# A change to a kernel

A Trainium2 kernel in raw Bass. Each change is traced through the code before it is run; then its result is given, and at the end why.

## The inputs

From the reference program:

~~~python
kernel_name = 'mk_gps_d2_gnn_r64_843e61'
~~~

The reference program's inputs, by name, type and shape:

~~~text
x: float32 [128, 768]
src: int32 [2048]
dst: int32 [2048]
L0_gnn_W1: float32 [768, 6144]
L0_gnn_a_src1: float32 [8, 768]
L0_gnn_a_dst1: float32 [8, 768]
L0_gnn_b1: float32 [6144]
L0_gnn_W2: float32 [6144, 768]
L0_gnn_a_src2: float32 [1, 768]
L0_gnn_a_dst2: float32 [1, 768]
L0_gnn_b2: float32 [768]
L0_mix_Wqkv: float32 [2304, 768]
L0_mix_Wp: float32 [768, 768]
L0_mix_bp: float32 [768]
L0_mix_w_q: float32 [12, 64]
L0_mix_w_k: float32 [12, 64]
L0_ffn_w_router: float32 [8, 768]
L0_ffn_expert_bias: float32 [8]
L0_ffn_Wg: float32 [8, 1536, 768]
L0_ffn_Wu: float32 [8, 1536, 768]
L0_ffn_Wd: float32 [8, 768, 1536]
L0_ffn_sg: float32 [1536, 768]
L0_ffn_su: float32 [1536, 768]
L0_ffn_sd: float32 [768, 1536]
L1_gnn_W1: float32 [768, 256]
L1_gnn_a_src1: float32 [4, 64]
L1_gnn_a_dst1: float32 [4, 64]
L1_gnn_b1: float32 [256]
L1_gnn_W2: float32 [256, 256]
L1_gnn_a_src2: float32 [1, 256]
L1_gnn_a_dst2: float32 [1, 256]
L1_gnn_b2: float32 [256]
L1_gnn_Wm1: float32 [256, 256]
L1_gnn_bm1: float32 [256]
L1_gnn_Wm2: float32 [256, 768]
L1_gnn_bm2: float32 [768]
L1_mix_w_qkv: float32 [768, 2304]
L1_mix_w_proj: float32 [768, 768]
L1_mix_b_proj: float32 [768]
L1_ffn_P: float32 [8, 768, 16]
L1_ffn_C: float32 [8, 64, 16]
L1_ffn_W1: float32 [8, 64, 16, 32]
L1_ffn_b1: float32 [8, 64, 32]
L1_ffn_W2: float32 [8, 64, 32, 16]
L1_ffn_b2: float32 [8, 64, 16]
L1_ffn_G1: float32 [128, 256]
L1_ffn_g1b: float32 [256]
L1_ffn_G2: float32 [256, 768]
L1_ffn_g2b: float32 [768]
~~~

## The kernel

This version passes the check below. Parts that the changes do not touch are left out, as marked.

~~~python
from contextlib import ExitStack
import concourse.bass as bass
from concourse import mybir
P = 128
N = 128
D = 768
KD = D // P
HALF = D // 2
SLOT = 3072
R = 6
S = 3
H0 = 8
FS = 27
FB = 512
QKV0 = 0
TAIL0 = 27
FFN0 = 32
L1 = FFN0 + 3 * FS
NCH = L1 + 12
F32 = mybir.dt.float32
F32R = mybir.dt.float32r
BF16 = mybir.dt.bfloat16
I32 = mybir.dt.int32
U32 = mybir.dt.uint32
ALU = mybir.AluOpType
ACT = mybir.ActivationFunctionType
AX = mybir.AxisListType.X
PC = {}
_at = 0
for _n, _w in (("a1T", 96), ("b1", P), ("wr", 48), ("ebias", 8), ("gb1", 2), ("gb2", 2), ("bm1", 2), ("fg1b", 2)):
    PC[_n] = (_at, _at + _w)
    _at += _w
NSMALL = _at
FP, FB2, FCST = 2048, 2048 + D, 2048 + D + P
FCC, FG1 = 2048, 2560
FW2, FG2 = (2048, 0), 1024
PR0 = 1536
EPS = 1e-5
UNITS = 32
BIG = -1e30
SPREAD = (5, 4, 7)
HALVED = (0, 1, 2, 3, 5, 7)
LO_HALVED = HALVED + (FFN0, FFN0 + 1)
BLOCK = [(j, P * i) for j, n in enumerate((4, 2, 4, 2, 4)) for i in range(n)] + [(1, 0), (1, P)]
def chunk_len(c):
    if c in (4, 6, 8, 30, L1, L1 + 5):
        return 1536
    if c == L1 + 6:
        return FCST + 1
    if c == NCH - 1:
        return 2560
    return SLOT
def landed_at(c):
    return 16 * (c // R + 1)
def build(nc, x_d, src_d, dst_d, stream_d, small_d, wqb_d, wk_d, a2b_d, ga_d, brow_d, wsm_d, w13_d, out_d):
    with ExitStack() as ctx:
        def sb(name, shape, dt=F32):
            return ctx.enter_context(nc.sbuf_tensor(name, shape, dt))
        def sem(name):
            return ctx.enter_context(nc.semaphore(name))
        ps = ctx.enter_context(nc.psum_tensor("ps", [P, 8, 512], F32))
        raw = sb("raw", [P, R, SLOT])
        whi = sb("whi", [P, S, SLOT], F32R)
        wlo = sb("wlo", [P, S, SLOT], F32R)
        small = sb("small", [P, NSMALL])
        b1s = sb("b1s", [112, P], F32R)
        pick = sb("pick", [112, 48], F32R)
        pa = sb("pa", [P, 1024])
        xres = sb("xres", [P, D])
        xn = sb("xn", [P, D])
        xTh = sb("xTh", [P, KD, P], F32R)
        xTl = sb("xTl", [P, KD, P], F32R)
        ident = sb("ident", [P, P])
        ones = sb("ones", [P, P])
        iota = sb("iota", [P, P])
        cnt = sb("cnt", [P, P])
        cneg = sb("cneg", [P, P])
        brow = sb("brow", [97, D])
        stat = sb("stat", [P, 160])
        qkv = sb("qkv", [P, 3 * D])
        hsb = sb("hsb", [P, 2, D])
# ... lines 82 to 86 left out
        gz = sb("gz", [P, 1536])
        gqm = sb("gqm", [P, D])
        def sm(name):
            a, b = PC[name]
            return small[:, a:b]
        al = stat[:, 0:8]
        mx = stat[:, 8:12]
        nm = stat[:, 12:16]
        den = stat[:, 16:20]
        rcp = stat[:, 20:24]
        bst = stat[:, 24:36]
        mv = stat[:, 36:38]
        rstd = stat[:, 38:39]
        mhalf = stat[:, 39:51]
        comb = stat[:, 51:78]
        veps = stat[:, 78:79]
        mixa = stat[:, 80:92]
        mst = stat[:, 92:96]
        edg = stat[:, 96:128]
        awt = sb("awt", [12, P])
        wkb = gz[:, 384:384 + D]
        zt1, ATs, dg = gz[:, 0:P], gz[:, P:2 * P], gz[:, 2 * P:3 * P]
        hsf = hsb[:].rearrange("p a n -> p (a n)")
        by_t = lambda t: t.bitcast(BF16).rearrange("p (n t) -> p n t", t=8)
        iota16, e16 = by_t(gqm[:, 0:512]), stat[:, 144:160].bitcast(BF16)
        soh = [by_t(hsf[:, 0:512]), by_t(hsf[:, 512:1024])]
        doh = [by_t(hsf[:, 1024:1536]), by_t(yb[:, 0:512])]
        asb = [hsf[:, 0:FB], hsf[:, FB:2 * FB]]
        hhb = [gz[:, 0:FB], gz[:, FB:2 * FB]]
        L1Z, L1D, L1AT = gz[:, 0:512], gz[:, 512:1024], gz[:, 1024:1536]
        gT, gT2 = yb[:, 0:256], yb[:, 256:512]
        fT = yb[:, 512:768]
        xTf = hTs
        yT, k2 = hsb[:, 0, :], hsb[:, 1, :]
        wsm = qkv[:, 0:1024]
        zz, zTs = hsb[:, 1, 0:512], gqm[:, 256:384]
        scs, se, ww = ps[:, 4, :], gz[:, 512:1024], gz[:, 1024:1536]
        def part_of(c, a, n):
            return raw[:, c % R, a:a + n]
        PW, B2, CST = part_of(L1 + 6, FP, D), part_of(L1 + 6, FB2, P), part_of(L1 + 6, FCST, 1)
        CB, G1 = part_of(L1 + 7, FCC, 512), part_of(L1 + 7, FG1, 512)
        W2 = [part_of(L1 + 8, FW2[0], 1024), part_of(L1 + 11, FW2[1], 1024)]
        G2 = part_of(L1 + 11, FG2, 2 * D)
        w1 = [part_of(L1 + 6, 0, 2048), part_of(L1 + 7, 0, 2048), part_of(L1 + 8, 0, 2048), qkv[:, 0:2048]]
        hg = part_of(L1 + 6, 0, 2048)
        wcat, taken = part_of(L1 + 7, 0, 1024), part_of(L1 + 7, 1024, 512)
        whf = whi[:].rearrange("p s c -> p (s c)")
        w_ab = [whf[:, 2048 * p:2048 * (p + 1)] for p in range(4)]
        z_ab = whf[:, 8192:9216]
        wlf = wlo[:].rearrange("p s c -> p (s c)")
        expand, wTs = wlf[:, 0:2048], wlf[:, 2048:3072]
        tail_h, tail_l = (t[:].rearrange("p b n -> p (b n)")[:, 0:FB] for t in (xTh, xTl))
        cT, fold = eb[:, 0:256], eb[:, 512:576]
        tv, tden = gqm[:, 0:64], gqm[:, 64:72]
        t4 = gqm[:, 128:160]
        landed = [sem(f"landed{i}") for i in range(R)]
        hi_ready = sem("hi_ready")
        lo_ready = sem("lo_ready")
        used = sem("used")
        x_in = sem("x_in")
        first_in = {c: sem(f"first_in{c}") for c in HALVED}
        first_hi = sem("first_hi")
        first_lo = sem("first_lo")
        xf0_ready = sem("xf0_ready")
        cnt_ready = sem("cnt_ready")
        g_out = sem("g_out")
        al_ready = sem("al_ready")
        ffn_out = sem("ffn_out")
        tail_copied = sem("tail_copied")
        tail_ready = sem("tail_ready")
        edges_in = sem("edges_in")
        small_in = sem("small_in")
        wq_in = sem("wq_in")
        wk_in = sem("wk_in")
        brow_in = sem("brow_in")
        as2_in = sem("as2_in")
        ad2_in = sem("ad2_in")
        ga_in = sem("ga_in")
        out_in = sem("out_in")
        pool_chain = sem("pool_chain")
        consts = sem("consts")
        dve_chain = sem("dve_chain")
        onehots = sem("onehots")
# ... lines 170 to 244 left out
        z_ab_ready = sem("z_ab_ready")
        scores_out = sem("scores_out")
        top_ready = sem("top_ready")
        se_ready = sem("se_ready")
        top_exp = sem("top_exp")
        se_exp = sem("se_exp")
        wcat_ready = sem("wcat_ready")
        wT_out = sem("wT_out")
        wT_copied = [sem("wT_first"), sem("wT_second")]
        c_copied = sem("c_copied")
        f_out = sem("f_out")
        f_gelu = sem("f_gelu")
        hid_out = sem("hid_out")
        gelu_done = sem("gelu_done")
        Y_out = sem("Y_out")
        spread_out = sem("spread_out")
        weighted = sem("weighted")
        def onehot_of(a):
            return (iota16, e16[:, a:a + 8].unsqueeze(1).broadcast_to([P, P, 8]))
        def wait(eng, s, v):
            if not (isinstance(v, int) and v <= 0):
                eng.wait_ge(s, v)
        class Chain:
            def __init__(self, eng, s):
                self.eng, self.s, self.base, self.k = eng, s, 0, 0
            def link(self, ins):
                self.k += 1
                ins.then_inc(self.s, 1)
                self.eng.wait_ge(self.s, self.base + self.k)
        block = ctx.enter_context(nc.Block())
        @block.sync
        def _(sp):
            def load(c, k, land_extra=0):
                n = chunk_len(k)
                sp.dma_start(raw[:, k % R, 0:n], stream_d[c, :, 0:n] if isinstance(c, int)
                             else stream_d[bass.ds(c, 1), :, 0:n].rearrange("a p n -> (a p) n")).then_inc(landed[k % R], 16)
            def load_halves(c):
                a = SLOT // 2
                sp.dma_start(raw[:, c % R, 0:a], stream_d[c, :, 0:a]).then_inc(first_in[c], 16)
                sp.dma_start(raw[:, c % R, a:SLOT], stream_d[c, :, a:SLOT]).then_inc(landed[c % R], 16)
            sp.dma_start(xres[:], x_d).then_inc(x_in, 16)
            load_halves(0)
            load_halves(1)
            sp.dma_start(edg[:, 0:16].bitcast(I32), src_d).then_inc(edges_in, 16)
            sp.dma_start(edg[:, 16:32].bitcast(I32), dst_d).then_inc(edges_in, 16)
            load_halves(2)
            sp.dma_start(pa[:, 0:D], wqb_d).then_inc(wq_in, 16)
            load_halves(3)
            load(4, 4)
            sp.dma_start(small[:], small_d).then_inc(small_in, 16)
            load_halves(5)
            sp.dma_start(wkb, wk_d).then_inc(wk_in, 16)
            sp.dma_start(brow[0:2, :], brow_d[0:2, :]).then_inc(brow_in, 16)
            sp.dma_start(brow[32:34, :], brow_d[2:4, :]).then_inc(brow_in, 16)
            sp.dma_start(brow[64:65, :], brow_d[4:5, :]).then_inc(brow_in, 16)
            for c in range(R, 9):
                sp.wait_ge(lo_ready, c - R + 1)
                load_halves(c) if c in HALVED else load(c, c)
            with sp.Fori(9, TAIL0, R) as c:
                for k in range(R):
                    sp.wait_ge(lo_ready, c + (k - R + 1))
                    load(c + k, 9 + k)
            for c in range(TAIL0, 34):
                if c == 28:
                    sp.wait_ge(mix_dve, 8)
                    sp.dma_start(pa[:, 0:D], a2b_d[:, 0:D]).then_inc(as2_in, 16)
                    sp.dma_start(qkv[:, D:2 * D], a2b_d[:, D:2 * D]).then_inc(ad2_in, 16)
                sp.wait_ge(lo_ready, c - R + 1)
                load(c, c)
            with sp.Fori(34, L1 - 1, R) as c:
                for k in range(R):
                    sp.wait_ge(lo_ready, c + (k - R + 1))
                    load(c + k, 34 + k)
            for c in range(L1 - 1, L1 + 6):
                if c == L1:
                    sp.wait_ge(xn_ready, 4)
                    sp.dma_start(pa[:, 0:1024], ga_d).then_inc(ga_in, 16)
                    sp.dma_start(wsm, wsm_d).then_inc(wsm_in, 16)
                sp.wait_ge(lo_ready, c - R + 1)
                load(c, c)
            sp.wait_ge(gh_out, 1)
            load(L1 + 6, L1 + 6)
            for i, done in enumerate((4, 8, 12)):
                sp.wait_ge(block_out, done)
                load(L1 + 7 + i, L1 + 7 + i)
            sp.wait_ge(mlp_out, 1)
            sp.dma_start(w1[3], w13_d).then_inc(w13_in, 16)
            for i, done in enumerate((16, 18)):
                sp.wait_ge(block_out, done)
                load(L1 + 10 + i, L1 + 10 + i)
            for half in range(2):
                sp.wait_ge(x_ready, 1 + half)
                sp.dma_start(out_d[:, half * HALF:(half + 1) * HALF], xres[:, half * HALF:(half + 1) * HALF]).then_inc(out_in, 16)
            sp.wait_ge(out_in, 32)
        @block.gpsimd
        def _(pool):
            ch = Chain(pool, pool_chain)
            nc.gpsimd.iota(iota[:], pattern=[[1, P]], base=0, channel_multiplier=0,
                           allow_small_or_imprecise_dtypes=True).then_inc(consts, 1)
            ch.link(nc.gpsimd.memset(ident[:], 0.0))
            nc.gpsimd.affine_select(out=ident[:], in_=ident[:], compare_op=ALU.not_equal, fill=1.0, base=0,
                                    pattern=[[-1, P]], channel_multiplier=1).then_inc(consts, 1)
            nc.gpsimd.memset(ones[:], 1.0).then_inc(consts, 1)
            ch.link(nc.gpsimd.memset(mhalf, -0.5))
            nc.gpsimd.memset(brow[96:97, :], 0.0).then_inc(consts, 1)
            def rsqrt(n):
                pool.wait_ge(ln_var, n)
                nc.gpsimd.tensor_tensor(rstd, veps, mhalf[:, 0:1], ALU.pow).then_inc(ln_rstd, 1)
            pool.wait_ge(consts, 4)
            rsqrt(1)
            rsqrt(2)
            rsqrt(3)
            pool.wait_ge(ffn_out, 2)
            nc.gpsimd.memset(z_ab.bitcast(F32), 0.0).then_inc(z_cleared, 1)
            for i in range(2):
                pool.wait_ge(squares, i + 1)
                nc.gpsimd.tensor_tensor(stat[:, 112 + 6 * i:118 + 6 * i], stat[:, 100 + 6 * i:106 + 6 * i], mhalf[:, 0:6],
                                        ALU.pow).then_inc(norms_ready, 1)
            rsqrt(4)
        @block.scalar
        def _(act):
            def hi(c, k, land, need=None):
                n = chunk_len(k)
                act.wait_ge(landed[k % R], land)
                need = c - S + 1 if need is None else need
                wait(act, used, need)
                nc.scalar.activation(whi[:, k % S, 0:n], raw[:, k % R, 0:n], ACT.Copy).then_inc(hi_ready, 1)
            def his(c):
                hi(c, c, landed_at(c))
            def copy(out, in_, s):
                nc.scalar.activation(out, in_, ACT.Copy).then_inc(s, 1)
            def xT_hi(n):
                for half in range(2):
                    act.wait_ge(xT_out, 2 * n - 1 + half)
                    copy(xTh[:, 3 * half:3 * half + 3, :].rearrange("p b n -> p (b n)"), ps[:, 2 + half, 0:HALF], xTh_ready)
            def xT_first(n):
                act.wait_ge(xT_out, 2 * n - 1)
                copy(xTf[:, 0:HALF], ps[:, 2, 0:HALF], xf_ready[0])
            def qkv_copy(i, bank):
                act.wait_ge(used, i + 1)
                n = 512 if i < 4 else 256
                copy(qkv[:, 512 * i:512 * i + n], ps[:, bank, 0:n], qkv_copied)
            def mix_softmax(n):
                act.wait_ge(mix_dve, n)
                nc.scalar.activation(awt[:], ps[0:12, 5, 128:256], ACT.Exp, bias=mst[0:12, 1:2], scale=0.125,
                                     accum_out=mst[0:12, 2:3]).then_inc(mix_act, 1)
            def h_copy(h, d, part, s, v):
                act.wait_ge(s, v)
                wait(act, agg_out, h - 1)
                n = 512 if part == 0 else 256
                copy(hsb[:, d, 512 * part:512 * part + n], ps[:, part, 0:n], h_copied)
            def soft_exp(n):
                act.wait_ge(score_ready, n)
                nc.scalar.activation(zt1, zt1, ACT.Exp, bias=nm[:, 0:1]).then_inc(exp_done, 1)
            def AT_copy(n):
                act.wait_ge(AT_out, n)
                copy(ATs, ps[:, 4, 128:256], AT_copied)
            def hT_copy(h):
                act.wait_ge(hT_out, h + 1)
                wait(act, al_out, h)
                copy(hTs[:, 0:512], ps[:, 7, :], hT_copied)
                copy(hTs[:, 512:768], ps[:, 4, 256:512], hT_copied)
            def elu_exp(n):
                act.wait_ge(agg_out, n)
                y = ps[:, 2:4, 0:HALF]
                wait(act, oTl_ready, n - 1)
                nc.scalar.activation(eb[:].rearrange("p (a n) -> p a n", a=2), y, ACT.Exp)
                nc.scalar.activation(yb[:].rearrange("p (a n) -> p a n", a=2), y, ACT.Relu).then_inc(y_ready, 1)
            def o_hi(n, free, s=used):
                act.wait_ge(elu_ready, n)
                wait(act, s, free)
                nc.scalar.activation(oTh[:], yb[:], ACT.Copy, bias=-1.0).then_inc(oTh_ready, 1)
            halves2 = (slice(0, SLOT // 2), slice(SLOT // 2, SLOT))
            def hi_half(c, half):
                if half:
                    act.wait_ge(landed[c % R], landed_at(c))
                else:
                    act.wait_ge(first_in[c], 16)
                    wait(act, used, c - S + 1)
                copy(whi[:, c % S, halves2[half]], raw[:, c % R, halves2[half]], hi_ready if half else first_hi)
            def hi_halves(c):
                hi_half(c, 0)
                hi_half(c, 1)
            hi_half(0, 0)
            xT_hi(1)
            hi_half(0, 1)
            hi_halves(1)
            hi_halves(2)
            qkv_copy(0, 0)
            hi_halves(3)
            qkv_copy(1, 1)
            his(4)
            qkv_copy(2, 2)
            hi_halves(5)
            qkv_copy(3, 3)
            mix_softmax(2)
            his(6)
            hi_half(7, 0)
            qkv_copy(4, 7)
            act.wait_ge(mix_pe, 2)
            copy(mixa, ps[:, 5, 256:268], mix_act)
            hi_half(7, 1)
            h_copy(0, 0, 0, used, 6)
            his(8)
# ... lines 449 to 452 left out
            act.wait_ge(mix_pe, 5)
            copy(mixa, ps[:, 5, 256:268], mix_act)
            h_copy(1, 1, 0, used, 8)
            act.wait_ge(landed[10 % R], landed_at(10))
            nc.scalar.activation(whi[:, 10 % S, halves2[0]], raw[:, 10 % R, halves2[0]], ACT.Copy)
            soft_exp(1)
            h_copy(1, 1, 1, used, 9)
            copy(whi[:, 10 % S, halves2[1]], raw[:, 10 % R, halves2[1]], hi_ready)
            AT_copy(1)
            hT_copy(1)
# ... lines 463 to 509 left out
            def silu(j, d, done):
                act.wait_ge(used, done)
                wait(act, hh_ready, j - 1)
                nc.scalar.activation(asb[d], ps[:, d, :], ACT.Silu).then_inc(silu_done, 1)
            def hT_hi(j, free):
                act.wait_ge(T_out, j + 1)
                act.wait_ge(used, free)
                copy(oTh[:, 0:FB], ps[:, 4, :], hTh_ready)
            silu(0, 0, 33)
            his(35)
            def fstep(j, c, d, k, land, last=False):
                hi(c + 2, k + 2, land(k + 2))
                silu(j, d, c + 1)
                hT_hi(j - 1, c)
                hi(c + 3, k + 3, land(k + 3))
                if not last:
                    hi(c + 4, k + 4, land(k + 4))
# ... lines 527 to 534 left out
            def relu2(out, col, name, s, n):
                act.wait_ge(s, n)
                for b in range(2):
                    nc.scalar.activation(out[:, b * P:(b + 1) * P], ps[:, 7, col + b * P:col + (b + 1) * P], ACT.Relu,
                                         bias=sm(name)[:, b:b + 1]).then_inc(relu_ready, 1)
            def q_square(bank, n, at, done):
                act.wait_ge(block_out, done)
                copy(yT[:, at:at + n], ps[:, bank, 0:n], q_copied)
                nc.scalar.activation(xn[:, at:at + n], ps[:, bank, 0:n], ACT.Square).then_inc(q_squared, 1)
            def k_square(bank, n, at, done):
                act.wait_ge(block_out, done)
                nc.scalar.activation(k2[:, at:at + n], ps[:, bank, 0:n], ACT.Square).then_inc(k_squared, 1)
            def w1_round(p):
                if p < 3:
                    act.wait_ge(landed[(L1 + 6 + p) % R], landed_at(L1 + 6 + p))
                else:
                    act.wait_ge(w13_in, 16)
                copy(w_ab[p], w1[p], w1_rounded)
# ... lines 553 to 596 left out
            def gelu(u, d):
                act.wait_ge(hid_out, u + 1)
                wait(act, Y_out, u - 3)
                nc.scalar.activation(hg[:, 512 * d:512 * d + 512], ps[:, d, :], ACT.Gelu_apprx_tanh).then_inc(gelu_done, 1)
# ... lines 601 to 615 left out
        def _(dve):
            ch = Chain(dve, dve_chain)
            link = ch.link
            V = nc.vector
            def lo(c, k):
                n = chunk_len(k)
                dve.wait_ge(hi_ready, c + 1)
                V.tensor_tensor(wlo[:, k % S, 0:n], raw[:, k % R, 0:n], whi[:, k % S, 0:n].bitcast(F32),
                                ALU.subtract).then_inc(lo_ready, 1)
            def los(c):
                lo(c, c)
            def add_half(half, bank):
                a = slice(half * HALF, (half + 1) * HALF)
                link(V.tensor_tensor(xres[:, a], ps[:, bank, 0:HALF], xres[:, a], ALU.add))
            def stats_half(half):
                return V.bn_stats(bst[:, 6 * half:6 * half + 6], xres[:, half * HALF:(half + 1) * HALF])
            def residual(b0, s, v):
                for half in range(2):
                    dve.wait_ge(s, v + half)
                    add_half(half, b0 + half)
                    ins = stats_half(half)
                link(ins)
            def layernorm(n):
                link(V.bn_aggr(mv, bst))
                V.tensor_scalar(veps, mv[:, 1:2], EPS, None, ALU.add).then_inc(ln_var, 1)
                dve.wait_ge(ln_rstd, n)
                for half in range(2):
                    a = slice(half * HALF, (half + 1) * HALF)
                    V.tensor_scalar(xn[:, a], xres[:, a], mv[:, 0:1], rstd, ALU.subtract, ALU.mult).then_inc(xn_ready, 1)
            def xT_lo(n):
                for half in range(2):
                    dve.wait_ge(xTh_ready, 2 * n - 1 + half)
                    b3 = slice(3 * half, 3 * half + 3)
                    V.tensor_tensor(xTl[:, b3, :].rearrange("p b n -> p (b n)"), ps[:, 2 + half, 0:HALF],
                                    xTh[:, b3, :].bitcast(F32).rearrange("p b n -> p (b n)"),
                                    ALU.subtract).then_inc(xTl_ready, 1)
            def xT_second(n):
                dve.wait_ge(xT_out, 2 * n)
                V.tensor_copy(xTf[:, HALF:D], ps[:, 3, 0:HALF]).then_inc(xf_ready[1], 1)
            def add_bias(n, b0):
                dve.wait_ge(bias_out, n)
                V.tensor_tensor(xres[:].rearrange("p (a n) -> p a n", a=2), ps[:, b0:b0 + 2, 0:HALF],
                                xres[:].rearrange("p (a n) -> p a n", a=2), ALU.add).then_inc(bias_added, 1)
            dve.wait_ge(consts, 1)
            link(V.tensor_copy(iota16, iota[:].unsqueeze(2).broadcast_to([P, P, 8])))
            dve.wait_ge(x_in, 16)
            stats_half(0)
            link(stats_half(1))
            layernorm(1)
            def lo_part(c, half):
                dve.wait_ge(hi_ready, c + 1)
                a = slice(half * (SLOT // 2), (half + 1) * (SLOT // 2))
                return V.tensor_tensor(wlo[:, c % S, a], raw[:, c % R, a], whi[:, c % S, a].bitcast(F32), ALU.subtract)
            def lo_half(c, half):
                if c in HALVED and not half:
                    dve.wait_ge(first_hi, HALVED.index(c) + 1)
                else:
                    dve.wait_ge(hi_ready, c + 1)
                a = slice(half * (SLOT // 2), (half + 1) * (SLOT // 2))
                V.tensor_tensor(wlo[:, c % S, a], raw[:, c % R, a], whi[:, c % S, a].bitcast(F32),
                                ALU.subtract).then_inc(lo_ready if half else first_lo, 1)
            def lo_halves(c):
                lo_half(c, 0)
                lo_half(c, 1)
            lo_half(0, 0)
            xT_lo(1)
            lo_half(0, 1)
            lo_halves(1)
            lo_half(2, 0)
            dve.wait_ge(edges_in, 32)
            dve.wait_ge(consts, 4)
            link(V.tensor_copy(e16, edg.bitcast(I32)))
            for i in range(2):
                V.tensor_tensor(soh[i], *onehot_of(8 * i), ALU.is_equal).then_inc(onehots, 1)
            lo_half(2, 1)
            lo_half(3, 0)
            for i in range(2):
                V.tensor_tensor(doh[i], *onehot_of(16 + 8 * i), ALU.is_equal).then_inc(onehots, 1)
            lo_half(3, 1)
            def head_scores():
                V.tensor_reduce(mixa, xn[:].rearrange("p (h c) -> p h c", c=64), AX, ALU.add).then_inc(mix_dve, 1)
            halves = lambda t: t.rearrange("p (a n) -> p a n", a=2)
            def mix_max(n_pe):
                dve.wait_ge(mix_pe, n_pe)
                link(V.tensor_reduce(mst[0:12, 0:1], ps[0:12, 5, 128:256], AX, ALU.max))
                V.tensor_scalar(mst[0:12, 1:2], mst[0:12, 0:1], -0.125, None, ALU.mult).then_inc(mix_dve, 1)
            def mix_norm(n_act):
                dve.wait_ge(mix_act, n_act)
                link(V.reciprocal(mst[0:12, 3:4], mst[0:12, 2:3]))
                V.tensor_scalar(awt[:], awt[:], mst[0:12, 3:4], None, ALU.mult).then_inc(mix_dve, 1)
            by_head = lambda t: t.rearrange("p (h c) -> p h c", c=64)
            def mix_weigh(n_act, t):
                dve.wait_ge(mix_act, n_act)
                return V.tensor_tensor(by_head(xn[:]), by_head(t), mixa.unsqueeze(2).broadcast_to([P, 12, 64]), ALU.mult)
            dve.wait_ge(wq_in, 16)
            dve.wait_ge(qkv_copied, 2)
# ... lines 712 to 716 left out
            mix_max(1)
            lo_half(5, 0)
            dve.wait_ge(cnt_ready, 1)
            mix_norm(1)
            lo_half(5, 1)
            link(mix_weigh(2, qkv[:, 0:D]))
            dve.wait_ge(wk_in, 16)
# ... lines 724 to 737 left out
            link(V.tensor_copy(b1s[:], sm("b1")[0:112, :]))
            V.tensor_tensor(b1s[64:112, :], sm("b1")[64:112, :], b1s[64:112, :].bitcast(F32), ALU.subtract).then_inc(b1_ready, 1)
            def alpha_diag(h):
                dve.wait_ge(al_out, h + 1)
                wait(dve, E_out, h)
                link(V.tensor_copy(al[:, 0:2], ps[:, 4, 0:2]))
                V.tensor_scalar(dg, ident[:], al[:, 0:1], None, ALU.mult).then_inc(diag_ready, 1)
            def scores(n, e_ap, z, ad):
                dve.wait_ge(E_out, n)
                link(V.scalar_tensor_tensor(z, e_ap, ad, cneg[:], ALU.add, ALU.add))
                link(V.scalar_tensor_tensor(z, z, 0.2, z, ALU.mult, ALU.max))
                V.tensor_reduce(nm[:, 0:1], z, AX, ALU.max, negate=True).then_inc(score_ready, 1)
            def weights(n, z):
                dve.wait_ge(exp_done, n)
                link(V.scalar_tensor_tensor(z, z, 1.0, cnt[:], ALU.mult, ALU.mult, accum_out=den[:, 0:1]))
                link(V.reciprocal(rcp[:, 0:1], den[:, 0:1]))
                V.tensor_scalar(z, z, rcp[:, 0:1], None, ALU.mult).then_inc(A_ready, 1)
            def elu(n):
                dve.wait_ge(y_ready, n)
                V.scalar_tensor_tensor(yb[:], eb[:], 1.0, yb[:], ALU.min, ALU.add).then_inc(elu_ready, 1)
            def o_lo(n):
                dve.wait_ge(oTh_ready, n)
                V.scalar_tensor_tensor(oTl[:], yb[:], -1.0, oTh[:].bitcast(F32), ALU.add, ALU.subtract).then_inc(oTl_ready, 1)
            alpha_diag(0)
            lo_part(9, 0)
            scores(1, ps[:, 4, P:2 * P], zt1, al[:, 1:2])
            mix_weigh(4, qkv[:, D:2 * D]).then_inc(mix_dve, 1)
            weights(1, zt1)
            lo_part(9, 1).then_inc(lo_ready, 1)
            dve.wait_ge(mix_pe, 6)
            dve.wait_ge(qkv_copied, 5)
# ... lines 769 to 774 left out
            def step(h, c, d, k, last=False):
                lo(c + 2, k + 2)
                scores(h, ps[:, 4, P:2 * P], zt1, al[:, 1:2])
                weights(h, zt1)
                lo(c + 3, k + 3)
                if not last:
                    lo(c + 4, k + 4)
                else:
                    V.tensor_tensor(xres[:], xres[:], qkv[:, 0:D], ALU.add)
                elu(h)
                alpha_diag(h)
                o_lo(h)
# ... lines 787 to 801 left out
            V.tensor_tensor(xTl[:].rearrange("p b n -> p (b n)")[:, 512:768], ps[:, 1, 0:256],
                            xTh[:].rearrange("p b n -> p (b n)")[:, 512:768].bitcast(F32), ALU.subtract).then_inc(mix_dve, 1)
            los(28)
            lo_part(29, 0)
            elu(8)
            lo_part(29, 1).then_inc(lo_ready, 1)
            o_lo(8)
            los(30)
# ... lines 810 to 857 left out
            def hT_lo(j):
                dve.wait_ge(hTh_ready, j + 1)
                V.tensor_tensor(oTl[:, 0:FB], ps[:, 4, :], oTh[:, 0:FB].bitcast(F32), ALU.subtract).then_inc(hTl_ready, 1)
            def hid(j, d, done):
                dve.wait_ge(silu_done, j + 1)
                dve.wait_ge(used, done)
                wait(dve, T_out, j - 1)
                cj = comb[:, j:j + 1] if isinstance(j, int) else stat[:, bass.ds(j + 51, 1)]
                V.scalar_tensor_tensor(hhb[d], asb[d], cj, ps[:, 2 + d, :], ALU.mult, ALU.mult).then_inc(hh_ready, 1)
            hid(0, 0, 34)
            los(35)
            def fstep(j, c, d, k, last=False):
                lo(c + 2, k + 2)
                hT_lo(j - 1)
                lo(c + 3, k + 3)
                hid(j, d, c + 2)
                if not last:
                    lo(c + 4, k + 4)
# ... lines 876 to 880 left out
            dve.wait_ge(tail_copied, 1)
            V.tensor_tensor(tail_l, ps[:, 4, :], tail_h.bitcast(F32), ALU.subtract).then_inc(tail_ready, 1)
            residual(5, ffn_out, 1)
            layernorm(3)
# ... lines 885 to 903 left out
            link(V.scalar_tensor_tensor(L1Z, L1Z, 0.2, L1Z, ALU.mult, ALU.max))
            V.tensor_reduce(nm, b4(L1Z), AX, ALU.max, negate=True).then_inc(score_ready, 1)
            sums = stat[:, 124:136]
            rn = stat[:, 112:124]
# ... lines 908 to 914 left out
            def w1_split(p):
                dve.wait_ge(w1_rounded, p + 1)
                V.scalar_tensor_tensor(w_ab[p], w_ab[p].bitcast(F32), CST, w1[p], ALU.mult, ALU.add).then_inc(w_ab_ready, 1)
            dve.wait_ge(q_squared, 2)
            V.tensor_reduce(stat[:, 100:106], b6(xn[:]), AX, ALU.add).then_inc(squares, 1)
            V.tensor_reduce(sums[:, 0:6], b6(yT), AX, ALU.add)
            dve.wait_ge(gh_copied, 2)
# ... lines 922 to 928 left out
            link(V.scalar_tensor_tensor(z, z, 0.2, z, ALU.mult, ALU.max))
            V.tensor_reduce(nm[:, 0:1], z, AX, ALU.max, negate=True).then_inc(score_ready, 1)
            dve.wait_ge(exp_done, 14)
            link(V.scalar_tensor_tensor(z, z, 1.0, cnt[:], ALU.mult, ALU.mult, accum_out=den[:, 0:1]))
# ... lines 933 to 938 left out
            dve.wait_ge(k_squared, 2)
            V.tensor_reduce(stat[:, 110:112], b6(k2[:, 512:D]), AX, ALU.add).then_inc(squares, 1)
            link(V.tensor_reduce(sums[:, 10:12], b6(ps[:, 3, 0:256]), AX, ALU.add))
            w1_split(0)
# ... lines 943 to 972 left out
            V.tensor_tensor(zz4[:, :, 1, :], ps[:, 0, 0:P].rearrange("p (s r) -> p s r", r=16), zz4[:, :, 0, :],
                            ALU.subtract).then_inc(zz_ready, 1)
            dve.wait_ge(scores_out, 1)
            for s in range(8):
# ... lines 977 to 980 left out
            V.tensor_tensor(t4.rearrange("p (s k) -> p s k", k=4), v3[:, :, 0:4], v3[:, :, 0:1].broadcast_to([P, 8, 4]),
                            ALU.subtract).then_inc(top_ready, 1)
            V.tensor_tensor(by_s(se), by_s(scs), v3[:, :, 0:1].broadcast_to([P, 8, 64]), ALU.subtract).then_inc(se_ready, 1)
            link(V.memset(v3[:, :, 4:8], 3e38))
            for g in range(2):
# ... lines 986 to 1000 left out
                link(V.tensor_copy(w4[:, :, 0, :].bitcast(F32R), w3))
                V.tensor_tensor(w4[:, :, 1, :], w3, w4[:, :, 0, :], ALU.subtract).then_inc(wcat_ready, 1)
            dve.wait_ge(wT_out, 2)
            V.tensor_copy(wTs[:, 512:1024], ps[:, 7, :]).then_inc(wT_copied[1], 1)
            def weigh_hidden(u, d):
                dve.wait_ge(gelu_done, u + 1)
                dve.wait_ge(spread_out, u + 1)
                b = hg[:, 512 * d:512 * d + 512]
                V.tensor_tensor(b, b, ps[:, SPREAD[u % 3], :], ALU.mult).then_inc(weighted, 1)
            for u in range(UNITS):
                weigh_hidden(u, u % 4)
            for half in range(2):
                dve.wait_ge(F_out, 5 + half)
                a = slice(half * HALF, (half + 1) * HALF)
                V.tensor_tensor(xres[:, a], ps[:, 2 + half, 0:HALF], xres[:, a], ALU.add).then_inc(x_ready, 1)
        @block.tensor
        def _(pe):
            mm = nc.tensor.matmul
            def ready(c):
                pe.wait_ge(lo_ready, c + 1)
            def part3(out, sh, sl, wh, wl, first, last, shared=False):
                mm(out, sh, wh, start=first, stop=False, skip_group_check=shared)
                mm(out, sh, wl, start=False, stop=False, skip_group_check=shared)
                return mm(out, sl, wh, start=False, stop=last, skip_group_check=shared)
            def up(out, k, n, xh, xl):
                for t in range(KD):
                    ins = part3(out, xh[:, t, :], xl[:, t, :], whi[:, k % S, t * n:(t + 1) * n],
                                wlo[:, k % S, t * n:(t + 1) * n], t == 0, t == KD - 1)
                return ins
            def down(banks, k, off, ts, sh, sl, first=False, last=False):
                for i, t in enumerate(ts):
                    for half in range(2):
                        a = off + i * D + half * HALF
                        ins = part3(ps[:, banks[half], 0:HALF], sh[:, t * P:(t + 1) * P], sl[:, t * P:(t + 1) * P],
                                    whi[:, k % S, a:a + HALF], wlo[:, k % S, a:a + HALF],
                                    first and i == 0, last and i == len(ts) - 1)
                return ins
            def transpose6(src, n):
                for half in range(2):
                    pe.wait_ge(xn_ready, 2 * n - 1 + half)
                    for b in range(3 * half, 3 * half + 3):
                        ins = nc.tensor.transpose(ps[:, 2 + half, (b % 3) * P:(b % 3 + 1) * P], src[:, b * P:(b + 1) * P], ident[:])
                    ins.then_inc(xT_out, 1)
            def halves_up(c, n, bank, ln=0, between=None):
                for t in range(KD):
                    if t == 0:
                        pe.wait_ge(first_lo, LO_HALVED.index(c) + 1)
                    elif t == 3:
                        if between:
                            between()
                        ready(c)
                    if ln and t % 3 == 0:
                        pe.wait_ge(xTh_ready, 2 * ln - 1 + t // 3)
                        pe.wait_ge(xTl_ready, 2 * ln - 1 + t // 3)
                    a = slice(t * n, (t + 1) * n)
                    ins = part3(ps[:, bank, 0:n], xTh[:, t, :], xTl[:, t, :], whi[:, c % S, a], wlo[:, c % S, a],
                                t == 0, t == KD - 1)
                ins.then_inc(used, 1)
            def bias(banks, row, n, first=False, last=False):
                pe.wait_ge(brow_in, 48)
                for half in range(2):
                    ins = mm(ps[:, banks[half], 0:HALF], ones[row:row + n, :], brow[row:row + n, half * HALF:(half + 1) * HALF],
                             start=first, stop=last)
                return ins
            ones16 = ones[:].bitcast(BF16)
            def keep_busy(n, bank):
                for _ in range(n):
                    mm(ps[:, bank, 0:256], ones16[:, 0:P], ones16[:, 0:256], start=True, stop=True)
            pe.wait_ge(consts, 4)
            keep_busy(10, 7)
            transpose6(xn, 1)
            keep_busy(9, 7)
            def up_chunk(c, k, n, bank):
                ready(c)
                up(ps[:, bank, 0:n], k, n, xTh, xTl).then_inc(used, 1)
            def to_rows(v):
                pe.wait_ge(mix_dve, v)
                nc.tensor.transpose(ps[0:12, 5, 128:256], mixa, ident[:]).then_inc(mix_pe, 1)
            def to_columns(v):
                pe.wait_ge(mix_dve, v)
                nc.tensor.transpose(ps[:, 5, 256:268], awt[:], ident[0:12, 0:12]).then_inc(mix_pe, 1)
            def total(v):
                pe.wait_ge(mix_dve, v)
                for half in range(2):
                    ins = mm(ps[:, 5 + half, 0:HALF], ones[:], xn[:, half * HALF:(half + 1) * HALF], start=True, stop=True)
                ins.then_inc(mix_pe, 1)
            def src_spread(h, n):
                pe.wait_ge(diag_ready, n)
                mm(ps[:, 4, P:2 * P], ones[:], dg, start=True, stop=True).then_inc(E_out, 1)
            def A_transpose(n):
                pe.wait_ge(A_ready, n)
                nc.tensor.transpose(ps[:, 4, P:2 * P], zt1, ident[:]).then_inc(AT_out, 1)
            def h_transpose(h, d):
                pe.wait_ge(h_copied, 2 * h + 2)
                wait(pe, hT_copied, 2 * h)
                for b in range(4):
                    nc.tensor.transpose(ps[:, 7, b * P:(b + 1) * P], hsb[:, d, b * P:(b + 1) * P], ident[:])
                wait(pe, AT_copied, h)
                for b in range(4, 6):
                    ins = nc.tensor.transpose(ps[:, 4, (b - 2) * P:(b - 1) * P], hsb[:, d, b * P:(b + 1) * P], ident[:])
                ins.then_inc(hT_out, 1)
            def aggregate(h, d):
                pe.wait_ge(AT_copied, h + 1)
                wait(pe, y_ready, h)
                for b in range(KD):
                    out = ps[:, 2 + b // 3, (b % 3) * P:(b % 3 + 1) * P]
                    mm(out, hsb[:, d, b * P:(b + 1) * P], ATs, start=True, stop=False)
                    r = pick[:, 6 * h + b:6 * h + b + 1] if isinstance(h, int) else pick[:, bass.ds(h * 6 + b, 1)]
                    ins = mm(out, b1s[:], r.broadcast_to([112, P]), start=False, stop=True)
                ins.then_inc(agg_out, 1)
            def alphas(h):
                pe.wait_ge(hT_copied, 2 * h + 2)
                for b in range(KD):
                    a = (small[:, 12 * h + 2 * b:12 * h + 2 * b + 2] if isinstance(h, int)
                         else small[:, bass.ds(h * 12 + 2 * b, 2)])
                    ins = mm(ps[:, 4, 0:2], hTs[:, b * P:(b + 1) * P], a, start=b == 0, stop=b == KD - 1)
                ins.then_inc(al_out, 1)
            def zero_start(banks):
                for b in banks:
                    mm(ps[:, b, 508:512], brow[96:97, 0:P], brow[96:97, 0:4], start=True, stop=False)
            halves_up(0, 512, 0, ln=1)
            halves_up(1, 512, 1)
            halves_up(2, 512, 2)
            for i in range(2):
                pe.wait_ge(onehots, 3 + i)
                for t in range(8):
                    ins = mm(ps[:, 4, 0:P], doh[i][:, :, t], soh[i][:, :, t], start=i + t == 0, stop=i + t == 8)
            ins.then_inc(count_out, 1)
            halves_up(3, 512, 3)
            to_rows(1)
            up_chunk(4, 4, 256, 7)
            pe.wait_ge(qkv_copied, 1)
            halves_up(5, 512, 0, between=lambda: to_columns(3))
            total(4)
            pe.wait_ge(qkv_copied, 2)
            up_chunk(6, 6, 256, 1)
            pe.wait_ge(qkv_copied, 5)
            pe.wait_ge(small_in, 16)
            pe.wait_ge(cnt_ready, 1)
            h_transpose(0, 0)
            to_rows(5)
            halves_up(7, 512, 0, between=lambda: alphas(0))
            to_columns(7)
            src_spread(0, 1)
            up_chunk(8, 8, 256, 1)
# ... lines 1146 to 1153 left out
            def step(h, c, d, k):
                pe.wait_ge(h_copied, 2 * h - 1)
                up_chunk(c, k, 512, 0)
                src_spread(h - 1, h)
                ready(c + 1)
                pe.wait_ge(h_copied, 2 * h)
                up(ps[:, 1, 0:256], k + 1, 256, xTh, xTl).then_inc(hb_out, 1)
# ... lines 1161 to 1191 left out
            def down_half(half, bank, k, off, ts, sh, sl, last=False):
                for i, t in enumerate(ts):
                    a = off + i * D + half * HALF
                    ins = part3(ps[:, bank, 0:HALF], sh[:, t * P:(t + 1) * P], sl[:, t * P:(t + 1) * P],
                                whi[:, k % S, a:a + HALF], wlo[:, k % S, a:a + HALF], False, last and i == len(ts) - 1)
                return ins
            pe.wait_ge(oTl_ready, 8)
            for half in range(2):
# ... lines 1200 to 1206 left out
                ins = down_half(half, 5 + half, 30, 0, (4, 5), oTh, oTl, last=True)
                ins.then_inc(used if half else g_out, 1)
            ready(31)
            down((0, 1), 31, 0, (2, 3), xhf, xlf)
# ... lines 1211 to 1216 left out
            for half in range(2):
                mm(ps[:, half, 0:HALF], ATs, hsb[:, 0, half * HALF:(half + 1) * HALF], start=False, stop=True).then_inc(F_out, 1)
            zero_start((5, 6))
            keep_busy(14, 7)
            transpose6(xn, 2)
            keep_busy(8, 7)
            def T(j, d):
                pe.wait_ge(hh_ready, j + 1)
                wait(pe, hTl_ready, j)
                for b in range(4):
                    ins = nc.tensor.transpose(ps[:, 4, b * P:(b + 1) * P], hhb[d][:, b * P:(b + 1) * P], ident[:])
                ins.then_inc(T_out, 1)
# ... lines 1229 to 1236 left out
            def fstep(j, c, d, k):
                wait(pe, silu_done, j - 1)
                up_chunk(c, k, 512, d)
                T(j - 1, 1 - d)
                up_chunk(c + 1, k + 1, 512, 2 + d)
                ready(c + 2)
                pe.wait_ge(hTl_ready, j)
                down((5, 6), k + 2, 0, (0, 1, 2, 3), oTh, oTl).then_inc(used, 1)
# ... lines 1245 to 1263 left out
            keep_busy(4, 7)
            bias((0, 1), 32, 2, first=True, last=True).then_inc(bias_out, 1)
            keep_busy(12, 7)
            transpose6(xn, 3)
            keep_busy(5, 7)
            def there(c):
                pe.wait_ge(landed[c % R], landed_at(c))
            there(L1)
            for t in range(KD):
# ... lines 1273 to 1276 left out
            def qkv_block(j):
                i = j // 4
                c, n = L1 + 1 + i, 512 if i < 4 else 256
                if j % 4 == 0:
                    there(c)
                for t in range(KD):
                    ins = mm(ps[:, BLOCK[j][0], BLOCK[j][1]:BLOCK[j][1] + P], part_of(c, t * n + (j % 4) * P, P), xTf[:, t * P:(t + 1) * P],
                             start=t == 0, stop=t == KD - 1)
                ins.then_inc(block_out, 1)
# ... lines 1286 to 1288 left out
            pe.wait_ge(diag_ready, 10)
            mm(ps[:, 6, :], ones[:], L1D, start=True, stop=True).then_inc(spread4_out, 1)
            for j in range(2, 7):
                qkv_block(j)
# ... lines 1293 to 1310 left out
            pe.wait_ge(diag_ready, 11)
            mm(ps[:, 6, 0:P], ones[:], L1D[:, 0:P], start=True, stop=True).then_inc(spread4_out, 1)
            qkv_block(10)
            qkv_block(11)
# ... lines 1315 to 1331 left out
            def rows_768(lhs, rhs, first, last):
                for half in range(2):
                    ins = mm(ps[:, 2 + half, 0:HALF], lhs, rhs[:, half * HALF:(half + 1) * HALF], start=first, stop=last)
                return ins
# ... lines 1336 to 1355 left out
            keep_busy(4, 4)
            bias((6, 7), 64, 1, first=True, last=True).then_inc(bias_out, 1)
            keep_busy(16, 4)
            transpose6(xn, 4)
# ... lines 1360 to 1368 left out
            pe.wait_ge(zT_copied, 1)
            mm(ps[:, 4, :], zTs, CB, start=True, stop=True).then_inc(scores_out, 1)
            pe.wait_ge(zz_ready, 1)
            for p in range(4):
# ... lines 1373 to 1375 left out
            def hidden(u):
                wait(pe, gelu_done, u - 3)
                b, g = unit(u)
                for i in range(2):
                    p = 2 * g + i
                    ins = mm(ps[:, u % 4, 256 * i:256 * i + 256], w_ab[p][:, b * P:(b + 1) * P], z_ab[:, 256 * p:256 * p + 256],
                             start=True, stop=True)
                ins.then_inc(hid_out, 1)
            def spread_weights(u):
                wait(pe, weighted, u - 2)
                b, g = unit(u)
                mm(ps[:, SPREAD[u % 3], :], expand[:, b * P:(b + 1) * P], wTs[:, 512 * g:512 * g + 512],
                   start=True, stop=True).then_inc(spread_out, 1)
            def project(u, last=False):
                pe.wait_ge(weighted, u + 1)
                b, g = unit(u)
                for s4 in range(4):
                    at = (16 * s4 + b) * 16
                    ins = mm(ps[32 * s4:32 * s4 + 16, 6, g * P:(g + 1) * P], W2[g][:, at:at + 16],
                             hg[:, 512 * (u % 4) + s4 * P:512 * (u % 4) + (s4 + 1) * P], start=False, stop=last,
                             skip_group_check=True)
                ins.then_inc(Y_out, 1)
# ... lines 1398 to 1442 left out
def kernel(**inputs):
# ... lines 1444 to 1447 left out
    def up(w, c0, n):
        return w[:, c0:c0 + n].reshape(KD, P, n).transpose(1, 0, 2).reshape(P, KD * n)
    def down(w, k0, n):
        return w[k0 * P:(k0 + n) * P].reshape(n, P, D).transpose(1, 0, 2).reshape(P, n * D)
    stream = np.zeros((NCH, P, SLOT), np.float32)
    def put(c, *parts):
        at = 0
        for p in parts:
            stream[c, :, at:at + p.shape[1]] = p
            at += p.shape[1]
        assert at == chunk_len(c)
    def put_qkv(cs, w):
        for i, c in enumerate(cs):
            put(c, up(w, 512 * i, 512 if i < 4 else 256))
# ... lines 1462 to 1532 left out
    aps = [nc.dram_tensor(k, v.shape, mybir.dt.from_np(v.dtype), kind="ExternalInput").ap() for k, v in arrays.items()]
    out = nc.dram_tensor("out_d", (N, D), F32, kind="ExternalOutput").ap()
# ... lines 1535 to 1537 left out
~~~

## The check

Each version is built for the chip and then run in the instruction-level simulator with its race detector on. The run must end, and the outputs must be finite and agree with the reference within bounds. A version can fail by a data race, a semaphore race, a deadlock, NaN or inf, wrong values, a read of memory that it has not written, or a refusal by the build. The simulator fills memory that was never written with NaN and refuses most reads of bytes that still belong to an earlier tile. The race detector takes semaphore waits and drains, with what follows from them, as order. Queue order serves between TensorE's matmuls and transposes, except in the row-tile case below; on another engine it does not order a compute instruction's write after an earlier compute instruction's read, whatever the distance. It also counts as data races, when nothing orders them, two engines on one PSUM bank and 32-partition quadrant, reads included; two matmuls from different row tiles of one tiling mode into one bank and quadrant; and two Pool instructions in which different Q7 cores both read or both write the same 16 partitions, the cores being counted from each operand's start partition. A wait on an engine's compute instruction covers its earlier compute instructions. Most reads of SBUF or PSUM bytes last written under another tensor's name are refused, padding included.

## Change 1, to the kernel above

~~~diff
--- before.py
+++ after.py
@@ -39,7 +39,8 @@
 UNITS = 32
 BIG = -1e30
 SPREAD = (5, 4, 7)
-HALVED = (0, 1, 2, 3, 5, 7)
+HALVED = (1, 2, 3, 5, 7)
+PIECE = 1024
 LO_HALVED = HALVED + (FFN0, FFN0 + 1)
 BLOCK = [(j, P * i) for j, n in enumerate((4, 2, 4, 2, 4)) for i in range(n)] + [(1, 0), (1, P)]
 def chunk_len(c):
@@ -107,8 +108,7 @@
         wkb = gz[:, 384:384 + D]
         zt1, ATs, dg = gz[:, 0:P], gz[:, P:2 * P], gz[:, 2 * P:3 * P]
         hsf = hsb[:].rearrange("p a n -> p (a n)")
-        by_t = lambda t: t.bitcast(BF16).rearrange("p (n t) -> p n t", t=8)
-        iota16, e16 = by_t(gqm[:, 0:512]), stat[:, 144:160].bitcast(BF16)
+        by_t = lambda t: t.bitcast(BF16).rearrange("p (t n) -> p t n", t=8)
         soh = [by_t(hsf[:, 0:512]), by_t(hsf[:, 512:1024])]
         doh = [by_t(hsf[:, 1024:1536]), by_t(yb[:, 0:512])]
         asb = [hsf[:, 0:FB], hsf[:, FB:2 * FB]]
@@ -143,8 +143,11 @@
         hi_ready = sem("hi_ready")
         lo_ready = sem("lo_ready")
         used = sem("used")
-        x_in = sem("x_in")
+        x_in = [sem("x_in_first"), sem("x_in_second")]
         first_in = {c: sem(f"first_in{c}") for c in HALVED}
+        pieces_in = [sem("pieces_in0"), sem("pieces_in1")]
+        pieces_hi = sem("pieces_hi")
+        pieces_lo = sem("pieces_lo")
         first_hi = sem("first_hi")
         first_lo = sem("first_lo")
         xf0_ready = sem("xf0_ready")
@@ -260,7 +263,7 @@
         spread_out = sem("spread_out")
         weighted = sem("weighted")
         def onehot_of(a):
-            return (iota16, e16[:, a:a + 8].unsqueeze(1).broadcast_to([P, P, 8]))
+            return (iota[:].unsqueeze(1).broadcast_to([P, 8, P]), edg[:, a:a + 8].unsqueeze(2).broadcast_to([P, 8, P]))
         def wait(eng, s, v):
             if not (isinstance(v, int) and v <= 0):
                 eng.wait_ge(s, v)
@@ -282,8 +285,11 @@
                 a = SLOT // 2
                 sp.dma_start(raw[:, c % R, 0:a], stream_d[c, :, 0:a]).then_inc(first_in[c], 16)
                 sp.dma_start(raw[:, c % R, a:SLOT], stream_d[c, :, a:SLOT]).then_inc(landed[c % R], 16)
-            sp.dma_start(xres[:], x_d).then_inc(x_in, 16)
-            load_halves(0)
+            for half in range(2):
+                sp.dma_start(xres[:, half * HALF:(half + 1) * HALF], x_d[:, half * HALF:(half + 1) * HALF]).then_inc(x_in[half], 16)
+            for i in range(3):
+                sp.dma_start(raw[:, 0, i * PIECE:(i + 1) * PIECE], stream_d[0, :, i * PIECE:(i + 1) * PIECE]).then_inc(
+                    pieces_in[i] if i < 2 else landed[0], 16)
             load_halves(1)
             sp.dma_start(edg[:, 0:16].bitcast(I32), src_d).then_inc(edges_in, 16)
             sp.dma_start(edg[:, 16:32].bitcast(I32), dst_d).then_inc(edges_in, 16)
@@ -339,12 +345,12 @@
         @block.gpsimd
         def _(pool):
             ch = Chain(pool, pool_chain)
-            nc.gpsimd.iota(iota[:], pattern=[[1, P]], base=0, channel_multiplier=0,
-                           allow_small_or_imprecise_dtypes=True).then_inc(consts, 1)
             ch.link(nc.gpsimd.memset(ident[:], 0.0))
             nc.gpsimd.affine_select(out=ident[:], in_=ident[:], compare_op=ALU.not_equal, fill=1.0, base=0,
                                     pattern=[[-1, P]], channel_multiplier=1).then_inc(consts, 1)
             nc.gpsimd.memset(ones[:], 1.0).then_inc(consts, 1)
+            nc.gpsimd.iota(iota[:], pattern=[[1, P]], base=0, channel_multiplier=0,
+                           allow_small_or_imprecise_dtypes=True).then_inc(consts, 1)
             ch.link(nc.gpsimd.memset(mhalf, -0.5))
             nc.gpsimd.memset(brow[96:97, :], 0.0).then_inc(consts, 1)
             def rsqrt(n):
@@ -425,9 +431,17 @@
             def hi_halves(c):
                 hi_half(c, 0)
                 hi_half(c, 1)
-            hi_half(0, 0)
+            def hi_piece(i):
+                if i < 2:
+                    act.wait_ge(pieces_in[i], 16)
+                else:
+                    act.wait_ge(landed[0], 16)
+                a = slice(i * PIECE, (i + 1) * PIECE)
+                copy(whi[:, 0, a], raw[:, 0, a], pieces_hi if i < 2 else hi_ready)
+            hi_piece(0)
             xT_hi(1)
-            hi_half(0, 1)
+            hi_piece(1)
+            hi_piece(2)
             hi_halves(1)
             hi_halves(2)
             qkv_copy(0, 0)
@@ -656,10 +670,9 @@
                 dve.wait_ge(bias_out, n)
                 V.tensor_tensor(xres[:].rearrange("p (a n) -> p a n", a=2), ps[:, b0:b0 + 2, 0:HALF],
                                 xres[:].rearrange("p (a n) -> p a n", a=2), ALU.add).then_inc(bias_added, 1)
-            dve.wait_ge(consts, 1)
-            link(V.tensor_copy(iota16, iota[:].unsqueeze(2).broadcast_to([P, P, 8])))
-            dve.wait_ge(x_in, 16)
+            dve.wait_ge(x_in[0], 16)
             stats_half(0)
+            dve.wait_ge(x_in[1], 16)
             link(stats_half(1))
             layernorm(1)
             def lo_part(c, half):
@@ -677,14 +690,23 @@
             def lo_halves(c):
                 lo_half(c, 0)
                 lo_half(c, 1)
-            lo_half(0, 0)
+            def lo_piece(i):
+                if i < 2:
+                    dve.wait_ge(pieces_hi, i + 1)
+                else:
+                    dve.wait_ge(hi_ready, 1)
+                a = slice(i * PIECE, (i + 1) * PIECE)
+                V.tensor_tensor(wlo[:, 0, a], raw[:, 0, a], whi[:, 0, a].bitcast(F32),
+                                ALU.subtract).then_inc(pieces_lo if i < 2 else lo_ready, 1)
+            lo_piece(0)
             xT_lo(1)
-            lo_half(0, 1)
+            lo_piece(1)
+            lo_piece(2)
             lo_halves(1)
             lo_half(2, 0)
             dve.wait_ge(edges_in, 32)
             dve.wait_ge(consts, 4)
-            link(V.tensor_copy(e16, edg.bitcast(I32)))
+            link(V.tensor_copy(edg, edg.bitcast(I32)))
             for i in range(2):
                 V.tensor_tensor(soh[i], *onehot_of(8 * i), ALU.is_equal).then_inc(onehots, 1)
             lo_half(2, 1)
@@ -1043,7 +1065,12 @@
                     ins.then_inc(xT_out, 1)
             def halves_up(c, n, bank, ln=0, between=None):
                 for t in range(KD):
-                    if t == 0:
+                    if c == 0:
+                        if t in (0, 2):
+                            pe.wait_ge(pieces_lo, 1 + t // 2)
+                        elif t == 4:
+                            ready(0)
+                    elif t == 0:
                         pe.wait_ge(first_lo, LO_HALVED.index(c) + 1)
                     elif t == 3:
                         if between:
@@ -1124,7 +1151,7 @@
             for i in range(2):
                 pe.wait_ge(onehots, 3 + i)
                 for t in range(8):
-                    ins = mm(ps[:, 4, 0:P], doh[i][:, :, t], soh[i][:, :, t], start=i + t == 0, stop=i + t == 8)
+                    ins = mm(ps[:, 4, 0:P], doh[i][:, t, :], soh[i][:, t, :], start=i + t == 0, stop=i + t == 8)
             ins.then_inc(count_out, 1)
             halves_up(3, 512, 3)
             to_rows(1)
~~~

### Trace

1. Hunks in order.
 - Constants: `HALVED` loses 0, `PIECE = 1024` appears, and `LO_HALVED` follows `HALVED`.
 - Views: `iota16` (gqm 0:512) and `e16` (stat 144:160) go. `by_t` becomes `p (t n) -> p t n`.
 - Semaphores: `x_in` becomes a list of two. `pieces_in` (two), `pieces_hi` and `pieces_lo` are new. `first_in` loses key 0.
 - `onehot_of` compares `iota` with `edg`, both fp32, in shape [P, 8, P].
 - SP: x is loaded as two halves, and chunk 0 as three pieces into raw slot 0.
 - Pool: `iota` moves after the memset of `ones`.
 - ACT: `hi_piece(0..2)` replaces `hi_half(0, ...)`.
 - DVE: the `consts` 1 wait and the iota16 copy go, the x waits split, `lo_piece(0..2)` is new, and `edg` is converted in place.
 - PE: `halves_up` has a branch for c == 0, and the count matmuls index `[:, t, :]`.

2. Renumbering of the halved chunks. `first_hi` now rises at chunks 1, 2, 3, 5, 7, giving 1 to 5. DVE waits `HALVED.index(c) + 1`: chunk 1 waits 1, chunk 3 waits 3, chunk 7 waits 5. ACT issues `hi_halves(1)`, `(2)`, `(3)`, `(5)`, then `hi_half(7, 0)`, so the order matches. `first_lo` follows the same list, with 32 and 33 at values 6 and 7; PE uses `LO_HALVED.index(c) + 1`, and both sides shift together. On SP, `load_halves(c) if c in HALVED` in `range(R, 9)` reaches only 7, which has a `first_in` key. No printed line asks for key 0: `load_halves(0)`, `hi_half(0, ...)` and `lo_half(0, ...)` are all removed.

3. Chunk 0 loading. Pieces cover columns 0:1024, 1024:2048 and 2048:3072, exactly SLOT. Pieces 0 and 1 each have their own semaphore reaching 16; piece 2 gives `landed[0]` its first 16, equal to `landed_at(0)`. The Trainium skill's DMA page warns that DMAs sharing a semaphore can fill each other's counts. Is anything shared here? `landed[0]` is next raised by chunk 6, issued after `lo_ready` >= 1. That value comes only from `lo_piece(2)`, which waits for `hi_ready` 1, which comes from `hi_piece(2)` after its wait `landed[0], 16`. So the second increment follows the first wait, and no mix can occur.

4. Reuse of raw slot 0 by chunk 6. Its readers are three ACT copies and three DVE subtractions. `lo_ready` 1 is raised by the last subtraction; the wait covers earlier DVE instructions, and `hi_ready` covers the earlier ACT copies. All six reads are ordered before the overwrite.

5. The split on ACT and DVE. `hi_piece(0)` raises `pieces_hi` to 1, `hi_piece(1)` to 2, `hi_piece(2)` raises `hi_ready` to 1. DVE waits 1, 2, then `hi_ready` 1. Each read of `whi[:, 0, a]` is of a piece already written. `whi` and `wlo` slot 0 are new memory at that time, so no `used` wait is due. Chunk 3 later rewrites slot 0: `hi_half(3, 0)` waits `used` >= 1, raised after PE's `ready(0)`. DVE's write for chunk 3 comes after `first_hi` 3, which carries that same wait.

6. PE on chunk 0. For t = 0, columns are 0:512 and the wait is `pieces_lo` 1; t = 1 takes 512:1024, same piece. At t = 2 the wait is `1 + 2 // 2` = 2, covering 1024:2048 for t = 2, 3. At t = 4 `ready(0)` waits `lo_ready` 1, covering 2048:3072 for t = 4, 5. The `if ln and t % 3 == 0` block remains, so xTh and xTl are waited at t = 0 and t = 3. Chunk 0 has no `between`, so skipping the t == 3 arm loses nothing. For other chunks the `elif` arms behave as before.

7. Could the start deadlock? DVE: x halves, layernorm, `lo_piece(0)` needing only piece 0 from ACT. ACT: `hi_piece(0)`, then `xT_hi(1)` needing `xT_out` from PE. PE needs `xn_ready` and `consts` 4. DVE raises `xn_ready` in `layernorm(1)` before `lo_piece(0)`, and Pool's rstd needs `ln_var` only. Then `xT_lo(1)` follows `xTh_ready`, and pieces 1 and 2 follow on both engines. There is no cycle.

8. x in halves. `stats_half(0)` reads xres 0:384 after `x_in[0]`; `stats_half(1)` reads 384:768 after `x_in[1]`. The DMA of the second half touches other bytes than the first statistic. `layernorm` comes after both waits.

9. Pool order. `consts` is raised by affine_select, ones, iota and the brow memset: four, as the waits of 4 demand. Is the brow memset, starting at partition 96, exposed to the moved iota? Its core 0 serves partition 96, where core 6 wrote for the full-partition instructions. The Trainium skill's GPSIMD page says consecutive Pool instructions are not a barrier between the cores. `ch.link(nc.gpsimd.memset(mhalf, -0.5))` waits on a later instruction than iota, so iota is covered before brow starts. The affine_select still follows the linked memset of ident.

10. The removed `consts` 1 wait protected only the iota16 copy. The new reads of `iota` follow `dve.wait_ge(consts, 4)`, and 4 is the total, so iota has completed whichever increment lands last. `Chain` counts its own links, so the one fewer link shifts every following wait equally in the printed class.

11. In-place conversion `link(V.tensor_copy(edg, edg.bitcast(I32)))`. Both DMAs fill columns 0:16 and 16:32 of `edg`, waited by `edges_in` 32. Does a two-port mode break the overlap? The Trainium skill's VectorE page describes damage when source and destination are shifted; here each element replaces exactly its own word, both 4 bytes, so neither port overwrites an unread word of the other. Node numbers below 128 are exact in fp32. The link makes the result visible before the comparisons.

12. Comparisons. `iota[:].unsqueeze(1)` gives [P, 1, P] broadcast to [P, 8, P]; `edg[:, a:a + 8].unsqueeze(2)` gives [P, 8, 1] broadcast alike. a takes 0, 8, 16, 24, so the last slice ends at 32. Output: 512 fp32 words are 1024 bf16, or 8 × 128. All operands are in SBUF starting at partition 0, so the two-input rule on quadrants is met. Element [e, t, n] is 1 where edge t's node is n.

13. Count matmuls: `doh[i][:, t, :]` and `soh[i][:, t, :]` are [P, P] with unit step, holding the same matrices that `[:, :, t]` held before. `start` is true at i = t = 0 and `stop` at i = 1, t = 7. The waits of 3 and 4 on `onehots` still follow the writes of both pairs.

14. Later use of stat 96:128: printed writes (`squares` at 100, `sums` at 124, Pool at 112) come far later behind many DVE links, which cover the onehot reads. gqm and stat 144:160 merely lose an early writer, and no printed reader relied on it. Other writers in the left-out lines are not printed.

15. Weighing: no step leaves a failure. The riskiest new access is the piecewise read of slot 0 by PE, closed by `pe.wait_ge(pieces_lo, 1 + t // 2)` and `ready(0)` at t = 4; next is the in-place conversion, closed by word-for-word overlap and the link. The forecast is a run that ends with matching values.

Verdict before the run: it passes the check (chance of passing: 88 in 100).

### Result

The version passed the check.

## Why change 1 passed

A near version failed with a semaphore race:

~~~text
SemaphoreRace: DVE (I-788) waits for semaphore $109 x_in >= 16, which can be met by SP (I-52) (incremented it to 16) and also by SP (I-53) (incremented it to 32): on hardware the wait may pass after either.
~~~

From that version to this one:

~~~diff
--- before.py
+++ after.py
@@ -144,7 +144,7 @@
         lo_ready = sem("lo_ready")
         used = sem("used")
-        x_in = sem("x_in")
+        x_in = [sem("x_in_first"), sem("x_in_second")]
         first_in = {c: sem(f"first_in{c}") for c in HALVED}
-        pieces_in = sem("pieces_in")
+        pieces_in = [sem("pieces_in0"), sem("pieces_in1")]
         pieces_hi = sem("pieces_hi")
         pieces_lo = sem("pieces_lo")
@@ -287,8 +287,8 @@
                 sp.dma_start(raw[:, c % R, a:SLOT], stream_d[c, :, a:SLOT]).then_inc(landed[c % R], 16)
             for half in range(2):
-                sp.dma_start(xres[:, half * HALF:(half + 1) * HALF], x_d[:, half * HALF:(half + 1) * HALF]).then_inc(x_in, 16)
+                sp.dma_start(xres[:, half * HALF:(half + 1) * HALF], x_d[:, half * HALF:(half + 1) * HALF]).then_inc(x_in[half], 16)
             for i in range(3):
                 sp.dma_start(raw[:, 0, i * PIECE:(i + 1) * PIECE], stream_d[0, :, i * PIECE:(i + 1) * PIECE]).then_inc(
-                    pieces_in if i < 2 else landed[0], 16)
+                    pieces_in[i] if i < 2 else landed[0], 16)
             load_halves(1)
             sp.dma_start(edg[:, 0:16].bitcast(I32), src_d).then_inc(edges_in, 16)
@@ -434,5 +434,5 @@
             def hi_piece(i):
                 if i < 2:
-                    act.wait_ge(pieces_in, 16 * (i + 1))
+                    act.wait_ge(pieces_in[i], 16)
                 else:
                     act.wait_ge(landed[0], 16)
@@ -671,7 +671,7 @@
                 V.tensor_tensor(xres[:].rearrange("p (a n) -> p a n", a=2), ps[:, b0:b0 + 2, 0:HALF],
                                 xres[:].rearrange("p (a n) -> p a n", a=2), ALU.add).then_inc(bias_added, 1)
-            dve.wait_ge(x_in, 16)
+            dve.wait_ge(x_in[0], 16)
             stats_half(0)
-            dve.wait_ge(x_in, 32)
+            dve.wait_ge(x_in[1], 16)
             link(stats_half(1))
             layernorm(1)
~~~

The place most open to a break is the start, where transfers are split into more DMAs. x now arrives by two DMAs, and chunk 0 by three. Each of the first two pieces and each half of x has its own semaphore: `x_in[half]`, `pieces_in[i] if i < 2 else landed[0]`, and every wait is for 16, which one DMA alone can supply.

The near version put both x halves on one `x_in`. DVE waited 16 before `stats_half(0)`, and the message says that I-52 (to 16) and I-53 (to 32) could each meet that wait. The Trainium skill's DMA page gives the mechanism: a DMA's increment comes from up to 16 engines that finish independently, so with two in flight a count of 16 may mix both, and the first half may not have landed. The lines `dve.wait_ge(x_in[0], 16)` and `dve.wait_ge(x_in[1], 16)` remove that.

That version's `pieces_in` had the same form, with `16 * (i + 1)`; the message does not name it, so its failure is likely but not shown. `landed[0]` is shared with chunk 6, but that load waits for `lo_ready` >= 1, which follows the wait on piece 2. `edges_in` still takes two DMAs, yet its only printed wait is for the total, 32.

On a chip. No chip run of this version is shown, and a pass in the simulator leaves that open.

The trace in hindsight. Step 3 decided it for the pieces: one semaphore each, and `landed[0]` raised again only after its first wait. Step 8 treated x by bytes and by its separate waits but did not apply the shared-count warning to `x_in`, the very semaphore the near version failed on. Step 9 holds: affine_select is said to follow "the linked memset of ident", which is right, and the link on `mhalf` does cover the moved iota. Step 7 is wrong in one detail: it says that Pool's rstd needs `ln_var` only, but `pool.wait_ge(consts, 4)` also stands before `rsqrt(1)`; Pool's own earlier instructions raise that count, so the finding of no cycle stands. Steps 10 and 14 rest partly on left-out lines, the latter admitting it. The pass settles, for the simulator, the in-place `edg` conversion of step 11 and the later reuse of stat of step 14.

To carry over. When one DMA is split into several that are consumed piecemeal, check that each piece in flight has its own semaphore, or that every increment which a wait on a shared one does not count is ordered after that wait or after the increments it counts.
